# A change to a kernel

A Trainium2 kernel in raw Bass. Each change is traced through the code before it is run; then its result is given, and at the end why.

## The inputs

From the reference program:

~~~python
kernel_name = 'mk_gnn_resnorm_d1_gnn_r8_3df9fb'
_drawn_inputs = setup_inputs
def setup_inputs(seed: int=0):
    np.random.seed(seed)
    _w = jnp.asarray
    def _rec_inputs():
        import jax
        import jax.numpy as jnp
        _gk = jax.random.key(seed)
        x = -0.0006008 + 1.001 * jax.random.normal(jax.random.fold_in(_gk, 1), (6250, 128), jnp.float32)
        src = jax.random.randint(jax.random.fold_in(_gk, 2), (100000,), 0, 6250, jnp.int32)
        dst = jax.random.randint(jax.random.fold_in(_gk, 3), (100000,), 0, 6250, jnp.int32)
        _o = jnp.argsort(dst, stable=True)
        src = src[_o]
        dst = dst[_o]
        edge_attr_128 = 0.000167468 + 1.0002 * jax.random.normal(jax.random.fold_in(_gk, 11), (100000, 128), jnp.float32)
        return (x, src, dst, edge_attr_128)
    x, src, dst, edge_attr_128 = _rec_inputs()
    def _L0_gnn_setup():
        import jax, jax.numpy as jnp
        import numpy as np
        N_NODES = 2500
        N_EDGES = 40000
        D = 128
        LN_EPS = 1e-05
        key = jax.random.key(seed)
        k1, k2, k3, k4 = jax.random.split(key, 4)
        x = jax.random.normal(k1, (N_NODES, D), dtype=jnp.float32)
        edge_index = jax.random.randint(k2, (2, N_EDGES), 0, N_NODES, dtype=jnp.int64)
        edge_attr = jax.random.normal(k3, (N_EDGES, D), dtype=jnp.float32)
        W = jax.random.normal(k4, (3 * D, D), dtype=jnp.float32) / np.sqrt(3 * D)
        b = jnp.zeros((D,), dtype=jnp.float32)
        gamma = jnp.ones((D,), dtype=jnp.float32)
        beta = jnp.zeros((D,), dtype=jnp.float32)
        return {'x': x, 'edge_index': edge_index, 'edge_attr': edge_attr, 'W': W, 'b': b, 'gamma': gamma, 'beta': beta}
    _L0_gnn_all = _L0_gnn_setup()
    _L0_gnn_in = {k: v for k, v in _L0_gnn_all.items() if k in ('W', 'b', 'gamma', 'beta')}
    del _L0_gnn_all
    return {'x': x, 'src': src, 'dst': dst, 'edge_attr_128': edge_attr_128, 'L0_gnn_W': _L0_gnn_in['W'], 'L0_gnn_b': _L0_gnn_in['b'], 'L0_gnn_gamma': _L0_gnn_in['gamma'], 'L0_gnn_beta': _L0_gnn_in['beta']}
def setup_inputs(seed=0):
    import zlib
    import numpy as np
    out = dict(_drawn_inputs(seed))
    spreads = {'L0_gnn_b': (0.0, 0.1), 'L0_gnn_gamma': (1.0, 0.2), 'L0_gnn_beta': (0.0, 0.1)}
    factors = {}
    for name, (base, spread) in spreads.items():
        noise = np.random.default_rng([zlib.crc32(name.encode()), seed]).standard_normal(out[name].shape)
        drawn = base * np.exp(spread * noise) if base else spread * noise
        out[name] = jnp.asarray(drawn.astype(out[name].dtype))
    for name, factor in factors.items():
        out[name] = (out[name] * factor).astype(out[name].dtype)
    return out
~~~

## The kernel

This version passes the check below. Parts that the changes do not touch are left out, as marked.

~~~python
import concourse.bass as bass
from concourse import mybir
from contextlib import ExitStack
F32 = mybir.dt.float32
BF16 = mybir.dt.bfloat16
I32 = mybir.dt.int32
ALU = mybir.AluOpType
ACT = mybir.ActivationFunctionType
AX = mybir.AxisListType
P = 128
D = 128
LN_EPS = 1e-5
COLS = 8
GE = P * COLS
HALF = GE // 2
ROW = D + 1
RING = 4
UNIT = 256
UJ = UNIT // P
SJ = 2 * UJ
AHEAD = 3
LEAD = 22
HS_RING = 8
FETCH = 4
# ... lines 25 to 27 left out
WR = 3 * WN
DU = 7
DV = 8
DC = 16
def bass_gnn_resnorm(nc, x, src, dst, edge, W, b, gamma, beta, out):
    N = x.shape[0]
    E = src.shape[0]
    NB = -(-N // P)
    N_LAST = N - (NB - 1) * P
    NG = -(-E // GE)
    OVER = NG * GE - E
    C = NG * COLS
    BK = NB + 1
    NR = NG + 1
    NQ = -(-NB // 4)
    FUSED = 2 * NG - LEAD
    NLIST = 512
    W_MAX = NB * P - WN
# ... lines 46 to 72 left out
    with ctx:
        def sb(name, shape, dt=F32):
            return ctx.enter_context(nc.sbuf_tensor(name, shape, dt))
        def sem(name):
            return ctx.enter_context(nc.semaphore(name))
        def sems(name, n):
            return [sem(f"{name}{i}") for i in range(n)]
        bank = [ctx.enter_context(nc.psum_tensor(f"bank{i}", [P, 512], F32)) for i in range(8)]
# ... lines 81 to 84 left out
        ident = sb("ident", [P, P])
        ident_bf = sb("ident_bf", [P, P], BF16)
        minus_bf = sb("minus_bf", [P, P], BF16)
        before = sb("before", [P, P], BF16)
        not_before = sb("not_before", [P, P], BF16)
        ones_f = sb("ones_f", [P, P])
# ... lines 91 to 118 left out
        cnt = sb("cnt", [NR, BK])
        cum = sb("cum", [NR, BK])
# ... lines 121 to 132 left out
        fill = sb("fill", [P, UJ, ROW])
        x_in = sb("x_in", [P, NB, D])
        win_room = sb("win", [P, RING * D])
# ... lines 136 to 142 stand in the diff
        hs_low = [hs_room[:, k * SJ * ROW:(k + 1) * SJ * ROW].rearrange("p (j c) -> p j c", j=SJ) for k in range(HS_RING // 2)]
        pre_room = room[:, SUMS + TABA + HS:SUMS + TABA + HS + PRE]
# ... lines 145 to 159 stand in the diff
        put = small[0:NR, 0:2 * NB]
        fl_i = small[0:NR, 2 * NB:2 * NB + 2 * BK].bitcast(I32).rearrange("p (v b) -> p v b", v=2)
        at0 = 2 * NB + 2 * BK
        f_now = small[0:NR, at0:at0 + NB]
        n_new = small[0:NR, at0 + NB:at0 + 2 * NB]
        n_scan = small[0:NR, at0 + 2 * NB:at0 + 3 * NB]
        t_now = small[0:NR, at0 + 3 * NB:at0 + 3 * NB + 1]
# ... lines 167 to 170 left out
        only = small[:, at2:at2 + 4 * NB].rearrange("p (c b) -> p c b", c=4)
# ... lines 172 to 188 left out
        DM = DU * DC
# ... lines 190 to 205 left out
        hot = [hot_room[:, k * COLS * BK:(k + 1) * COLS * BK].rearrange("p (j b) -> p j b", j=COLS) for k in range(RING)]
        src_i = turn[:, 0:C].bitcast(I32)
        near_out = turn[0:NG, 2 * HALF:2 * HALF + HALF].bitcast(BF16)
        hi_i = turn[:, 2 * HALF + HALF:2 * HALF + HALF + C].bitcast(I32)
        prod = sb("prod", [P, COLS, BK])
        rank_f = sb("rank_f", [P, COLS])
        same = prod[:].rearrange("p j b -> p (j b)").bitcast(BF16)
# ... lines 213 to 220 stand in the diff
        junk_room = late[:, JUNK:JUNK + 2 * SJ * D]
        MORE_HS = JUNK + 2 * SJ * D
        hs_high = [late[:, MORE_HS + k * SJ * ROW:MORE_HS + (k + 1) * SJ * ROW].rearrange("p (j c) -> p j c", j=SJ) for k in range(HS_RING // 2)]
        hs = hs_low + hs_high
        assert MORE_HS + HS_RING // 2 * SJ * ROW <= NB * P
        junk = [junk_room[:, k * SJ * D:(k + 1) * SJ * D].rearrange("p (j d) -> p j d", j=SJ) for k in range(2)]
        b_rows = late[:, 0:RING * COLS * 3 * D // 2].bitcast(BF16).rearrange("p (k j c) -> p k j c", k=RING, j=COLS)
        b_part = late[:, 0:RING * COLS * 3 * D // 2].bitcast(BF16).rearrange("p (k j v d) -> p k j v d", k=RING, j=COLS, v=3)
# ... lines 229 to 242 stand in the diff
        ymv = y_small[:, NB * 6:NB * 8].rearrange("p (t c) -> p t c", t=NB)
        ystd = y_small[:, NB * 8:NB * 9]
        yrstd = y_small[:, NB * 9:NB * 10]
# ... lines 246 to 255 stand in the diff
        s_idx_in = sem("src_loaded")
        s_dst_in = sem("dst_loaded")
        s_w = sem("weights_loaded")
# ... lines 259 to 310 left out
        s_ar = sem("a_high_taken_off")
        s_amid = sem("a_mid_made")
        s_arr = sem("a_mid_taken_off")
# ... lines 314 to 319 stand in the diff
        eT_ready = sem("eT_copied")
        w_ready = sems("window_loaded", RING)
# ... lines 322 to 324 left out
        hot_made = sem("block_onehot_made")
        h_done = sem("edges_multiplied")
        rank_mm = sem("ranks_summed")
        rank_read = sem("ranks_read")
# ... lines 329 to 336 left out
        hs_ready = sems("hs_loaded", HS_RING)
        n_sel = sem("selectors_made")
# ... lines 339 to 346 left out
        n_o = sem("messages_summed")
        n_run = sem("runs_made")
# ... lines 349 to 358 left out
        f_out = sem("output_stored")
        FIRST_REPEATS = 14
# ... lines 361 to 367 stand in the diff
            return isinstance(n, int) and n + d < lim
        def group_trips(eng, step):
# ... lines 370 to 403 left out
        def hs_at(s, c, q, r, lag):
            if isinstance(s, int):
                m = s + lag
                if m < HS_TURN:
                    return m % HS_RING, m // HS_RING + 1
                return m % PAIRS, m // PAIRS + hs_base[m % PAIRS] + 1
            if r is None:
                k = (c + lag) % PAIRS
                return k, q + (c + lag) // PAIRS + (hs_base[k] + 1)
            return (c + lag) % HS_RING, r + ((c + lag) // HS_RING + 1)
        def hs_free(s, lag, drained):
# ... lines 415 to 423 stand in the diff
            return wide
        def trip_count(eng):
# ... lines 426 to 429 left out
        def slot(c, lag):
            return (c + lag) % RING
        block = ctx.enter_context(nc.Block())
        @block.sync
        def _(sp):
# ... lines 435 to 442 left out
            def load_edges(g, k):
                last = isinstance(g, int) and g == NG - 1
                sp.dma_start(e_sb[:, k, :].rearrange("p (h e) -> p h e", h=2), edge_last if last else edge_groups[g]).then_inc(e_ready[k], 16)
# ... lines 446 to 458 left out
            def fill_pad(bk):
                at = sp.value_load(pad_i[0:1, bk:bk + 1], min_val=0, max_val=E + NB * UNIT)
# ... lines 461 to 465 left out
            def load_pair(s, c, q, r, drained=False):
                kk, _ = hs_at(s, c, q, r, FETCH)
                at = entry(sp, regs, off_i, s + FETCH, E + NB * UNIT)
                free = hs_free(s, FETCH, drained)
                if free is not None:
                    sp.wait_ge(n_pre, free)
                for v in range(2):
                    sp.dma_start(hs[kk][:, v * UJ:(v + 1) * UJ, :],
                                 rows_ap[bass.ds(at[v], UNIT), :].rearrange("(p j) c -> p j c", j=UJ)).then_inc(hs_ready[kk], 16)
            with sp.If_eq(groups_without_window(sp), 0):
                def load_near(g, k):
                    sp.dma_start(near_bc[:, k, :], near.ap()[bass.ds(g, 1), :].rearrange("o e -> (o e)").partition_broadcast(P)).then_inc(n_ready[k], 16)
                def load_window(g, k):
                    for h in range(2):
                        at = sp.value_load(w_i[0:1, bass.ds(h * NG + g, 1)], min_val=0, max_val=3 * W_MAX)
                        sp.dma_start(win[0:WR, k, h, :], tabB_parts[bass.ds(at, WR), :]).then_inc(w_ready[k], 16)
                load_near(0, 0)
                for k in range(4):
                    sp.wait_ge(s_tab[k], 16 * (NQ // 4 + (k < NQ % 4)))
# ... lines 485 to 488 left out
                def step(g, k, u):
# ... lines 490 to 505 left out
                    for h in range(2):
# ... lines 507 to 515 left out
                        if s + FETCH == HS_RING // 2:
                            sp.wait_ge(s_am, NQ)
# ... lines 518 to 560 left out
        def _(pool):
# ... lines 562 to 615 left out
            for c in range(NCH):
                yc = y[:, c * CH:(c + 1) * CH, :]
                nc.gpsimd.tensor_tensor(yc, yc, gain[:].unsqueeze(1).to_broadcast([P, CH, D]), ALU.mult).then_inc(f_gain, 1)
        @block.tensor
        def _(pe):
# ... lines 621 to 627 left out
            def x_turn(q):
# ... lines 629 to 637 left out
                mm.then_inc(s_xt, 1)
            def b_mult(q):
# ... lines 640 to 646 left out
                mm.then_inc(s_bm, 1)
            def b_minus_high(q):
                n = min(4, NB - 4 * q)
                pe.wait_ge(s_bhi, q + 1)
                pe.matmul(bank[B_BANK[q % 4]][:, 0:n * D], minus_bf[:], b_st[:, q % 4, 0:n, 0, :], start=False, stop=False,
                          skip_group_check=True).then_inc(s_br, 1)
            def b_minus_mid(q):
                n = min(4, NB - 4 * q)
                pe.wait_ge(s_bmid, q + 1)
                pe.matmul(bank[B_BANK[q % 4]][:, 0:n * D], minus_bf[:], b_st[:, q % 4, 0:n, 1, :], start=False, stop=True,
                          skip_group_check=True).then_inc(s_brr, 1)
            def count_digits():
                pe.wait_ge(s_digit, 1)
                pe.wait_ge(s_col, 1)
                for t in range(C // DC):
                    mm = pe.matmul(bank[2][0:DM, 0:DV * DC], from_u[:, t, :, :].rearrange("p u c -> p (u c)"), has_v[:, :, t * DC:(t + 1) * DC],
                                   start=(t == 0), stop=(t == C // DC - 1))
                mm.then_inc(s_dcnt, 1)
            def count_columns(i):
# ... lines 666 to 668 left out
                for t in range(4 * i, min(4 * i + 4, C // DC)):
                    mm = pe.matmul(o[:, t % 4 * DV * DC:(t % 4 + 1) * DV * DC], from_u[:, t, :, :].rearrange("p u c -> p (u c)"),
                                   has_v[:, :, t * DC:(t + 1) * DC], start=True, stop=True)
                mm.then_inc(s_cc, 1)
            def add_columns():
                pe.wait_ge(s_ccr, NCC)
                pe.wait_ge(s_fold, 1)
                for c in range(DC):
                    mm = pe.matmul(bank[O_BANK][0:2 * DU, 0:C // DC * DV], fold[:, c, :, :].rearrange("p o u -> p (o u)"),
                                   by_col[:, :, :, c], start=(c == 0), stop=(c == DC - 1))
                mm.then_inc(s_pc, 1)
            def count_groups():
                pe.wait_ge(s_pt, 1)
                for v in range(DV):
                    mm = pe.matmul(bank[T_BANK][0:NG, v:DU * DV:DV], by_pair[:, v, :, :].rearrange("p t o -> p (t o)"), u_of,
                                   start=True, stop=True)
                mm.then_inc(s_cnt, 1)
            def sum_counts():
                pe.wait_ge(s_cnt_r, 1)
                pe.matmul(bank[T_BANK][0:NR, 0:BK], upto[0:NR, 0:NR], cnt[:], start=True, stop=True).then_inc(s_cum, 1)
# ... lines 689 to 691 left out
            for q in range(NQ):
# ... lines 693 to 703 left out
                if q == 10:
                    pe.wait_ge(s_spread, 1)
                    pe.matmul(bank[3][:, 0:DU * DV], ones_f[0:DM, :], spread.rearrange("p u v -> p (u v)"), start=True, stop=True).then_inc(s_tot, 1)
                    pe.wait_ge(s_win, 1)
                    pe.matmul(bank[2][:, 128:2 * NG + 130], ones_f[0:NG, :], w_diag[:], start=True, stop=True).then_inc(s_wbc, 1)
            b_minus_high(NQ - 1)
            b_minus_mid(NQ - 2)
            b_minus_mid(NQ - 1)
# ... lines 712 to 724 stand in the diff
            def turn_edges(g, k, u, h):
                if h == 0:
                    pe.wait_ge(e_ready[k], u * 16 + 16)
                if not below(2 * g + h, 0, 1):
                    pe.wait_ge(eT_ready, 2 * g + h)
                for t in range(4):
                    j = 4 * h + t
                    mm = pe.transpose(bank[E_BANK][:, t * P:(t + 1) * P], e_sb[:, k, j * D:(j + 1) * D], ident[:])
                mm.then_inc(e_turned, 1)
            def a_mult(q):
# ... lines 735 to 743 left out
                pe.matmul(bank[A_BANK + q % 2][:, 0:n * D].rearrange("p (t d) -> p t d", t=n), ones_f[0:1, :],
                          bc[0:1, :].unsqueeze(1).to_broadcast([1, n, D]), start=False, stop=False, skip_group_check=True).then_inc(s_am, 1)
            def a_minus_high(q):
                n = min(4, NB - 4 * q)
                pe.wait_ge(s_ahi, q + 1)
                pe.matmul(bank[A_BANK + q % 2][:, 0:n * D], minus_bf[:], tabA[:, 4 * q:4 * q + n, 0, :], start=False, stop=False,
                          skip_group_check=True).then_inc(s_ar, 1)
            def a_minus_mid(q):
                n = min(4, NB - 4 * q)
                pe.wait_ge(s_amid, q + 1)
                pe.matmul(bank[A_BANK + q % 2][:, 0:n * D], minus_bf[:], tabA[:, 4 * q:4 * q + n, 1, :], start=False, stop=True,
                          skip_group_check=True).then_inc(s_arr, 1)
            def turn_units():
                pe.wait_ge(s_l0, 1)
                pe.matmul(bank[T_BANK][0:1, 0:NR], t_now, ident[0:NR, 0:NR], start=True, stop=True).then_inc(s_lt, 1)
            def spread_places():
                pe.wait_ge(s_lr, 1)
                pe.matmul(bank[T_BANK][:, 0:NLIST], ones_f[0:1, :], r_row, start=True, stop=True)
                for c in range(4):
                    mm = pe.matmul(bank[O_BANK][:, c:c + 1], r_row[:, c * P:(c + 1) * P], ones_f[0:1, 0:1], start=True, stop=True)
                mm.then_inc(s_lb, 1)
            def pick_rows():
                pe.wait_ge(s_l1, 1)
                for c in range(4):
                    mm = pe.matmul(bank[T_BANK][:, c * 2 * NB:(c + 1) * 2 * NB], chosen[:, c * P:(c + 1) * P], put, start=True, stop=True)
                mm.then_inc(s_l2, 1)
            def turn_entries():
                pe.wait_ge(s_l3, 1)
                for v in range(2):
                    for c in range(4):
# ... lines 774 to 799 stand in the diff
                if jj == 0:
                    pe.wait_ge(n_selTc, s + 2)
                    if not below(s, 1, 2):
                        pe.wait_ge(n_pre, s)
                for part in range(3):
                    mm = pe.matmul(bank[A_BANK + b2][:, jj * D:(jj + 1) * D], selT[b2][:, jj * P:(jj + 1) * P],
                                   tabA[:, bass.ds(at[jj // UJ], 1), part, :], start=(part == 0), stop=(part == 2))
                if jj == SJ - 1:
                    mm.then_inc(n_a, 1)
# ... lines 809 to 811 left out
            with pe.If_eq(groups_without_window(pe), 0):
# ... lines 813 to 818 left out
                def edge_tile(g, k, h, t):
# ... lines 820 to 829 left out
                    mm = pe.matmul(o, pick_t, win[0:WR, k, h, :], start=False, stop=(t == 3), skip_group_check=True)
                    if t == 3:
                        mm.then_inc(h_done, 1)
                ranks(0, 0)
                def step(g, k, u):
                    for h in range(2):
                        s, c, q, r = pair_of(g, h)
                        if not below(s, 1, 0):
                            if below(s, 0, 0):
                                pe.wait_ge(s_list, 1)
                                pe.wait_ge(s_alo, NQ)
                            at = entry(pe, regs, blk_i, s + 1, NB - 1)
                        summing, selecting = not below(s, -2, 0), not below(s, 1, 0)
                        if g > 0:
                            turn_edges(g, k, u, h)
                        elif h == 0:
                            first_edges(0)
                            first_edges(1)
                        t = 2 * g + h
# ... lines 849 to 866 stand in the diff
                        edge_tile(g, k, h, 3)
                        if selecting:
                            for jj in range(1, SJ):
                                select_tile(s, c, at, jj)
# ... lines 871 to 891 left out
            with pe.Else():
# ... lines 893 to 909 left out
                def step(g, k, u):
                    for h in range(2):
# ... lines 912 to 919 left out
                        for t in range(4):
                            mm = pe.matmul(bank[H_BANK + h][:, t * D:(t + 1) * D], eT[h][:, t * P:(t + 1) * P], wc[:, 2, :],
                                           start=True, stop=True)
                        mm.then_inc(h_done, 1)
                group_trips(pe, step)
                def step(s, c, q, r, on):
                    if on(1):
                        at = entry(pe, regs, blk_i, s + 1, NB - 1)
                    if on(-2):
                        sum_pair(s, c)
                    if on(1):
                        turn_selectors(s, c)
                        select_a(s, c, at)
# ... lines 933 to 935 left out
            def step(s, c, q, r, on):
                if on(1):
# ... lines 938 to 944 stand in the diff
            for c in range(NCH):
                lo, mid, hi = c * CH, c * CH + 4, (c + 1) * CH
                first, second = [bank[k] for k in Y_BANKS[c % 2]]
                if c >= 2:
                    pe.wait_ge(f_add, 2 * c - 2)
                pe.matmul(first[:], ident[:], x_in[:, lo:mid, :], start=True, stop=False)
# ... lines 951 to 953 left out
                pe.matmul(second[:, 0:(hi - mid) * D], ident[:], y2[:, mid:hi, :], start=False, stop=True).then_inc(f_px, 1)
        @block.scalar
        def _(act):
# ... lines 957 to 995 left out
            def stage_rows(g, k, h):
                act.wait_ge(h_done, 2 * g + h + 1)
                nc.scalar.copy(stage[:, k, 4 * h:4 * h + 4, 0:D],
                               bank[H_BANK + h][:].rearrange("p (t d) -> p t d", t=4)).then_inc(st_ready, 1)
# ... lines 1000 to 1014 left out
            def copy_selT(s, c):
# ... lines 1016 to 1019 left out
                nc.scalar.copy(selT[b2], turned).then_inc(n_selTc, 1)
# ... lines 1021 to 1028 left out
            def roots(s, c):
                b2 = c % 2
                act.wait_ge(n_ssq, s + 1)
                nc.scalar.activation(std[:, b2, :], ssq[:, b2, :], ACT.Sqrt, bias=eps128[:]).then_inc(n_std, 1)
# ... lines 1033 to 1101 left out
        def _(dve):
            chain = [0]
            def link(ins):
                chain[0] += 1
                ins.then_inc(s_dve, 1)
                dve.wait_ge(s_dve, chain[0])
# ... lines 1108 to 1200 left out
            nc.vector.tensor_tensor(spread, u_step.unsqueeze(2).to_broadcast([DM, DU, DV]),
                                    col_counts.unsqueeze(1).to_broadcast([DM, DU, DV]), ALU.mult).then_inc(s_spread, 1)
# ... lines 1203 to 1214 left out
            nc.vector.tensor_tensor(start[:], end_at[:], room_of[:], ALU.subtract).then_inc(s_base, 1)
# ... lines 1216 to 1219 left out
            def block_onehot(g, k, numbers):
                if not below(g, 0, RING):
                    dve.wait_ge(rank_mm, g - 2)
                nc.vector.tensor_tensor(hot[k], numbers.unsqueeze(1).to_broadcast([P, COLS, BK]),
                                        hi_bf[:, bass.ds(g * COLS, COLS)].unsqueeze(2).to_broadcast([P, COLS, BK]),
                                        ALU.is_equal).then_inc(hot_made, 1)
# ... lines 1226 to 1230 left out
            nc.vector.scalar_tensor_tensor(bc[:], vecs[:, 0, :], b_mean[:], sgn[:], ALU.subtract, ALU.mult).then_inc(s_bias, 1)
# ... lines 1232 to 1239 left out
            def copy_columns(i):
                n = min(4 * i + 4, C // DC) - 4 * i
                dve.wait_ge(s_cc, i + 1)
                nc.vector.tensor_copy(by_col[:, 4 * i:4 * i + n, :, :].rearrange("p t v c -> p (t v c)"),
                                      bank[COUNT_BANK[i % 2]][0:DM, 0:n * DV * DC]).then_inc(s_ccr, 1)
# ... lines 1245 to 1250 left out
            def read_counts():
                link(nc.vector.memset(cnt[:], 0.0))
                dve.wait_ge(s_cnt, 1)
                nc.vector.tensor_copy(cnt[0:NG, :], bank[T_BANK][0:NG, 0:BK]).then_inc(s_cnt_r, 1)
            QUARTER = (NG - FIRST_REPEATS) // 2
            blocks_ps = bank[A_BANK][:, 0:QUARTER * COLS].rearrange("p (g j) -> p g j", j=COLS)
            def blocks_to_psum(part):
                lo = FIRST_REPEATS + part * QUARTER
                dve.wait_ge(s_blo, NQ)
# ... lines 1260 to 1270 left out
            def list_rows():
# ... lines 1272 to 1276 left out
                link(nc.vector.scalar_tensor_tensor(f_now, more[0:NR, :], is_end[0:NR, :], fl_i[:, 0, 0:NB], ALU.mult, ALU.add))
                nc.vector.tensor_reduce(t_now, f_now, AX.X, ALU.add).then_inc(s_l0, 1)
                with nc.allow_low_precision(reason="integers below 2**24"):
                    nc.vector.tensor_reduce(t_old, fl_i[:, 1, 0:NB], AX.X, ALU.add)
                link(nc.vector.tensor_tensor(n_new, f_now, fl_i[:, 1, 0:NB], ALU.subtract))
                link(nc.vector.tensor_tensor_scan(n_scan, n_new, n_new, 0.0, ALU.add, ALU.bypass))
# ... lines 1283 to 1288 stand in the diff
                nc.vector.memset(behind[:, 0:1], 0.0)
                link(nc.vector.scalar_tensor_tensor(missing, bank[T_BANK][0:1, FIRST_FULL - 1:FIRST_FULL - 1 + STEPS], -4.0,
                                                    by_four[:, :, 0], ALU.add, ALU.subtract))
# ... lines 1292 to 1306 left out
            def list_groups():
# ... lines 1308 to 1310 left out
                nc.vector.scalar_tensor_tensor(chosen, bank[T_BANK][0:NR, 0:NLIST], t_old, below_end, ALU.is_ge, ALU.mult).then_inc(s_l1, 1)
# ... lines 1312 to 1324 left out
            def list_tables():
                dve.wait_ge(s_l4, 1)
                nc.vector.tensor_copy(blk_i, bank[T_BANK][0:1, :].rearrange("o (s v) -> o s v", v=2))
                nc.vector.tensor_copy(off_i, bank[O_BANK][0:1, :].rearrange("o (s v) -> o s v", v=2)).then_inc(s_list, 1)
            def clear_sums(i):
                lo, hi = i * NB // 4, (i + 1) * NB // 4
                nc.vector.memset(sums[:, lo:hi, :], 0.0).then_inc(s_ready, 1)
# ... lines 1332 to 1342 stand in the diff
                    dve.wait_ge(pos_ready, g)
                nc.vector.tensor_reduce(rank_f[:], prod[:], AX.X, ALU.add).then_inc(rank_sum, 1)
            def positions(g, k, u):
                dve.wait_ge(rank_sum, g + 1)
                if not below(g, 0, RING):
# ... lines 1348 to 1360 stand in the diff
                if not below(s, 0, 2):
                    dve.wait_ge(n_ssq, s - 1)
                    dve.wait_ge(n_msg, s - 1)
                nc.vector.tensor_tensor(pre[b2], bank[A_BANK + b2][:].rearrange("p (j d) -> p j d", j=SJ),
                                        hs[kk][:, :, 0:D], ALU.add).then_inc(n_pre, 1)
            def root_inverse(s, c):
# ... lines 1367 to 1370 left out
                nc.vector.reciprocal(rstd[:, b2, :], std[:, b2, :]).then_inc(n_rs, 1)
            def messages(s, c):
                b2 = (c - 1) % 2
                dve.wait_ge(n_rs, s)
                if not below(s, -1, 2):
                    dve.wait_ge(n_o, s - 2)
                for j in range(SJ):
# ... lines 1378 to 1388 stand in the diff
            dve.wait_ge(s_wi, 1)
            with dve.If_eq(groups_without_window(dve), 0):
                def dst_selectors(g, k, u):
                    dve.wait_ge(n_ready[k], u * 16 + 16)
# ... lines 1393 to 1399 stand in the diff
                def step(g, k, u):
                    last = isinstance(g, int) and g == NG - 1
                    k1, u1 = slot(k, 1), u + (k + 1) // RING
                    for h in range(2):
                        s, c, q, r = pair_of(g, h)
                        if not below(s, -3, 0):
                            at = entry(dve, regs, blk_i, s - 3, NB - 1)
                            add_run(s, c, at, 0)
                        if not below(s, -1, 0):
                            root_inverse(s, c)
                        if not below(s, -3, 0):
# ... lines 1411 to 1418 stand in the diff
                            if not last:
                                dst_selectors(g + 1, k1, u1)
                        elif not last:
# ... lines 1422 to 1433 stand in the diff
                        for i in range(2 * t, min(2 * t + 2, NCC)):
                            copy_columns(i)
# ... lines 1436 to 1458 left out
                    if 2 * g == LIST_AT + 8:
                        list_tables()
                        dve.wait_ge(s_list, 1)
                        nc.vector.tensor_copy(iota_ps, iota_row[:]).then_inc(s_iota_ps, 1)
                        dve.wait_ge(s_iota_ps, 1)
                every_group(step)
            with dve.Else():
                chain_fused, chain[0] = chain[0], after_setup
                dve.wait_ge(dst_t, 1)
                for q in range(4):
                    dve.wait_ge(s_tab[q], 16 * (NQ // 4 + (q < NQ % 4)))
# ... lines 1470 to 1490 left out
                list_entries()
                list_tables()
# ... lines 1493 to 1499 stand in the diff
                    last = isinstance(g, int) and g == NG - 1
                    k1, u1 = slot(k, 1), u + (k + 1) // RING
# ... lines 1502 to 1508 stand in the diff
                        kk = (k + 2) % RING
                        if not below(g, 2, RING):
                            dve.wait_ge(b_ready[kk], (u + (k + 2) // RING) * 16 * COLS)
                        dst_numbers(g + 2, kk)
# ... lines 1513 to 1530 left out
                def step(s, c, q, r, on):
                    if on(-3):
                        at = entry(dve, regs, blk_i, s - 3, NB - 1)
# ... lines 1534 to 1542 left out
                    if on(2):
                        selectors(s, c, q, r, iota_row[:])
                pair_trips(dve, step)
            def step(s, c, q, r, on):
                if on(-3):
                    at = entry(dve, regs, blk_i, s - 3, NB - 1)
# ... lines 1549 to 1559 stand in the diff
                    selectors(s, c, q, r, iota_row[:])
            drain_trips(dve, trip_count(dve), step)
            for c in range(NCH + 1):
# ... lines 1563 to 1577 left out
                if c > 0:
# ... lines 1579 to 1581 left out
                    nc.vector.scalar_tensor_tensor(yshift[:, lo:hi], ymv[:, lo:hi, 0], -1.0, yrstd[:, lo:hi],
                                                   ALU.mult, ALU.mult).then_inc(f_sc, 1)
# ... lines 1584 to 1608 left out
~~~

## The check

Each version is built for the chip and then run in the instruction-level simulator with its race detector on. The run must end, and the outputs must be finite and agree with the reference within bounds. A version can fail by a data race, a semaphore race, a deadlock, NaN or inf, wrong values, a read of memory that it has not written, or a refusal by the build. The simulator fills memory that was never written with NaN and refuses most reads of bytes that still belong to an earlier tile. The race detector takes semaphore waits and drains, with what follows from them, as order. Queue order serves between TensorE's matmuls and transposes, except in the row-tile case below; on another engine it does not order a compute instruction's write after an earlier compute instruction's read, whatever the distance. It also counts as data races, when nothing orders them, two engines on one PSUM bank and 32-partition quadrant, reads included; two matmuls from different row tiles of one tiling mode into one bank and quadrant; and two Pool instructions in which different Q7 cores both read or both write the same 16 partitions, the cores being counted from each operand's start partition. A wait on an engine's compute instruction covers its earlier compute instructions. Most reads of SBUF or PSUM bytes last written under another tensor's name are refused, padding included.

## Change 1, to the kernel above

~~~diff
--- before.py
+++ after.py
@@ -136,7 +136,8 @@
         w_sb = win_room[:, 0:3 * D].rearrange("p (t d) -> p t d", t=3)
         win = win_room[:].bitcast(BF16).rearrange("p (k h d) -> p k h d", k=RING, h=2)
         SUMS, TABA, HS, PRE = NB * ROW, NB * 3 * D // 2, HS_RING // 2 * SJ * ROW, 2 * SJ * D
-        room = sb("room", [P, BK * C // 2])
+        FOLD = SUMS + TABA + HS + PRE + 512
+        room = sb("room", [P, FOLD + DC * DU + DU + 2])
         sums = room[:, 0:SUMS].rearrange("p (t c) -> p t c", t=NB)
         tabA = room[:, SUMS:SUMS + TABA].bitcast(BF16).rearrange("p (t v d) -> p t v d", t=NB, v=3)
         hs_room = room[:, SUMS + TABA:SUMS + TABA + HS]
@@ -145,15 +146,12 @@
         pre = [pre_room[:, k * SJ * D:(k + 1) * SJ * D].rearrange("p (j d) -> p j d", j=SJ) for k in range(2)]
         selT_room = room[:, SUMS + TABA + HS + PRE:SUMS + TABA + HS + PRE + 512].bitcast(BF16)
         selT = [selT_room[:, k * SJ * P:(k + 1) * SJ * P] for k in range(2)]
-        assert SUMS + TABA + HS + PRE + 512 <= BK * C // 2
         by_col = room[0:DU * DC, SUMS + TABA:SUMS + TABA + C * DV // 2].bitcast(BF16).rearrange("p (t v c) -> p t v c", v=DV, c=DC)
         assert C * DV // 2 <= HS + PRE + 512
         by_pair = room[0:2 * DU, SUMS + TABA:SUMS + TABA + DV * NG].rearrange("p (v t o) -> p v t o", v=DV, o=2)
-        FOLD = SUMS + TABA + HS + PRE + 512
         fold = room[0:DU * DC, FOLD:FOLD + DC * DU].bitcast(BF16).rearrange("p (c o u) -> p c o u", c=DC, o=2)
         u_of = room[0:2 * DU, FOLD + DC * DU:FOLD + DC * DU + DU]
         parity = room[0:2 * DU, FOLD + DC * DU + DU:FOLD + DC * DU + DU + 2]
-        assert FOLD + DC * DU + DU + 2 <= BK * C // 2
         chosen = hs_room[0:NR, 0:NLIST]
         below_end = hs_room[0:NR, NLIST:2 * NLIST]
         small = hs_room[:, 2 * NLIST:4 * NLIST]
@@ -213,8 +211,10 @@
         pos_idx = sb("pos_idx", [P, RING, COLS], I32)
         late = sb("late", [P, NB * P])
         xT = late
-        sel = [late[:, k * SJ * P:(k + 1) * SJ * P].rearrange("p (j n) -> p j n", j=SJ) for k in range(RING)]
-        sel_top = [late[:, k * SJ * P:(k + 1) * SJ * P].bitcast(BF16).rearrange("p (j n h) -> p j n h", j=SJ, h=2)[:, :, :, 1] for k in range(RING)]
+        sel_more = sb("sel_more", [P, SJ * P])
+        sel_flat = [late[:, k * SJ * P:(k + 1) * SJ * P] for k in range(RING)] + [sel_more[:]]
+        sel = [r.rearrange("p (j n) -> p j n", j=SJ) for r in sel_flat]
+        sel_top = [r.bitcast(BF16).rearrange("p (j n h) -> p j n h", j=SJ, h=2)[:, :, :, 1] for r in sel_flat]
         MSG = RING * SJ * P
         msg_room = late[:, MSG:MSG + 2 * SJ * ROW].rearrange("p (k j c) -> p k j c", k=2, j=SJ)
         JUNK = MSG + 2 * SJ * ROW
@@ -229,14 +229,14 @@
         b_whole = turn[:, 2 * HALF:2 * HALF + HALF].rearrange("p (j d) -> p j d", j=4)
         dst_i = near_bc[:].rearrange("p k e -> p (k e)").bitcast(I32)[:, 0:C]
         dst_idx = sb("dst_idx", [P, RING, COLS], I32)
-        ssq = sb("ssq", [P, 2, SJ])
-        std = sb("std", [P, 2, SJ])
-        rstd = sb("rstd", [P, 2, SJ])
+        SCALES = MORE_HS + HS_RING // 2 * SJ * ROW
+        ssq, std, rstd = [late[:, SCALES + 2 * SJ * k:SCALES + 2 * SJ * (k + 1)].rearrange("p (v j) -> p v j", v=2) for k in range(3)]
+        assert SCALES + 6 * SJ <= NB * P
         CH = 7
         NCH = NB // CH
         ACT_CHUNKS = (1, 2, 4, 5)
         STD_LAG = 2
-        Y_BANKS = ((0, 1), (3, 4))
+        Y_BANKS = ((1, 2), (3, 4))
         y = sums[:, :, 0:D]
         y_small = p1[:, NB * D:NB * (D + 11)]
         ystat = y_small[:, 0:NB * 6].rearrange("p (t c) -> p t c", t=NB)
@@ -246,10 +246,11 @@
         yshift = y_small[:, NB * 10:NB * 11]
         B_BANK = (6, 7, 0, 1)
         E_BANK, H_BANK, T_BANK, A_BANK, O_BANK = 1, 2, 4, 5, 7
-        ranks_ps = bank[0][:, 0:BK]
+        ranks_early = bank[0][:, 0:BK]
+        ranks_ps = bank[T_BANK][:, 384:384 + BK]
         turned = bank[T_BANK][:].bitcast(BF16)[:, 0:SJ * P]
         iota_ps = bank[T_BANK][:, 256:256 + P]
-        o_ps = [bank[k][:, 0:2 * ROW].rearrange("p (v c) -> p v c", v=2) for k in (O_BANK, H_BANK)]
+        o_ps = [bank[k][:, 0:2 * ROW].rearrange("p (v c) -> p v c", v=2) for k in (O_BANK, 0)]
         s_iota = sem("iotas_made")
         s_zero = sem("pool_constants_made")
         s_const = sem("dve_constants_made")
@@ -314,6 +315,7 @@
         s_alo = sem("a_low_made")
         s_ready = sem("summing_rooms_cleared")
         s_iota_ps = sem("iota_in_psum")
+        s_rbase = sem("rank_bases_made")
         s_turn = sem("pool_turns")
         e_ready = sems("e_loaded", RING)
         e_turned = sem("e_turned")
@@ -361,7 +363,8 @@
         COUNT_BANK = (7, 4)
         NCC = -(-(C // DC) // 4)
         FOLD_AT, A_AT, LIST_AT = (NCC + 1) // 2, 7, 8
-        assert A_AT + NQ <= LEAD - 2 and LIST_AT + 10 <= LEAD - FETCH and FOLD_AT < LIST_AT
+        RANKS_AT = LIST_AT // 2 + 6
+        assert 2 * RANKS_AT <= LEAD and A_AT + NQ <= LEAD - 2 and LIST_AT + 10 <= LEAD - FETCH and FOLD_AT < LIST_AT
         U0 = 5
         U1 = (NG - 1) // RING - 1
         def below(n, d, lim):
@@ -415,9 +418,16 @@
             ring = PAIRS if drained else HS_RING
             return None if below(s, lag, ring) else s + (lag - ring + 1)
         def o_at(s, c, lag):
-            if isinstance(s, int):
-                return (s + lag) % 2 if s + lag >= FUSED - 2 else 0
-            return (c + lag) % 2
+            return (s + lag) % 2 if isinstance(s, int) else (c + lag) % 2
+        SEL_RING = RING + 1
+        SEL_TURN = (FUSED - 2) // (RING * SEL_RING) * (RING * SEL_RING)
+        def sel_at(s, c, lag, fused):
+            if fused and s + lag < SEL_TURN:
+                return (s + lag) % SEL_RING
+            return (c + lag) % RING
+        def sel_free(s, lag, fused):
+            ring = SEL_RING if fused and s + lag < SEL_TURN + RING else RING
+            return None if below(s, lag, ring) else s + (lag + 1 - ring)
         def groups_without_window(eng):
             wide = eng.alloc_register("wide_groups")
             eng.reg_load(wide, w_i[0:1, 2 * NG:2 * NG + 1])
@@ -712,13 +722,23 @@
             pe.wait_ge(s_blo, NQ)
             pe.wait_ge(s_base, 1)
             pe.wait_ge(s_wi, 1)
-            pe.matmul(ranks_ps, ones_f[0:1, :], start[0:1, :], start=True, stop=False, skip_group_check=True)
+            pe.matmul(ranks_early, ones_f[0:1, :], start[0:1, :], start=True, stop=False, skip_group_check=True)
             def ranks(g, k):
                 pe.wait_ge(hot_made, g + 1)
                 if not below(g, 0, 1):
                     pe.wait_ge(rank_read, g)
                     for j in range(COLS):
-                        pe.matmul(ranks_ps, not_before[:], hot[slot(k, -1)][:, j, :], start=False, stop=False, skip_group_check=True)
+                        pe.matmul(ranks_early, not_before[:], hot[slot(k, -1)][:, j, :], start=False, stop=False, skip_group_check=True)
+                for j in range(COLS):
+                    mm = pe.matmul(ranks_early, before[:], hot[k][:, j, :], start=False, stop=(j == COLS - 1), skip_group_check=True)
+                mm.then_inc(rank_mm, 1)
+            def ranks_from_base(g, k):
+                pe.wait_ge(hot_made, g + 1)
+                pe.wait_ge(rank_read, g)
+                if g == RANKS_AT:
+                    pe.wait_ge(s_rbase, 1)
+                    pe.wait_ge(s_iota_ps, 1)
+                pe.matmul(ranks_ps, ident[0:NG, g:g + 1].to_broadcast([NG, P]), cum[0:NG, :], start=True, stop=False, skip_group_check=True)
                 for j in range(COLS):
                     mm = pe.matmul(ranks_ps, before[:], hot[k][:, j, :], start=False, stop=(j == COLS - 1), skip_group_check=True)
                 mm.then_inc(rank_mm, 1)
@@ -774,26 +794,25 @@
                         mm = pe.matmul(bank[(T_BANK, O_BANK)[v]][0:1, c * P:(c + 1) * P], ent[:, v, c:c + 1], ident[:], start=True, stop=True)
                 mm.then_inc(s_l4, 1)
             regs = [pe.alloc_register(f"pe_blk{v}") for v in range(2)]
-            def sum_tile(s, c, jj, drained=False):
-                kk, o = slot(c, -2), o_ps[o_at(s, c, -2) if drained else 0]
+            def sum_tile(s, c, jj, fused=False):
+                kk, o = sel_at(s, c, -2, fused), o_ps[o_at(s, c, -2)]
                 if jj == 0:
                     pe.wait_ge(n_msg, s - 1)
-                    lag = 3 if drained and not (isinstance(s, int) and s < FUSED + 2) else 2
-                    if not below(s, -2, 1):
-                        pe.wait_ge(n_run, 2 * (s - lag))
-                mm = pe.matmul(o[:, jj // UJ, :], sel[kk][:, jj, :], msg_room[:, kk % 2, jj, :],
+                    if not below(s, -3, 1):
+                        pe.wait_ge(n_run, 2 * (s - 3))
+                mm = pe.matmul(o[:, jj // UJ, :], sel[kk][:, jj, :], msg_room[:, o_at(s, c, -2), jj, :],
                                start=(jj % UJ == 0), stop=(jj % UJ == UJ - 1))
                 if jj == SJ - 1:
                     mm.then_inc(n_o, 1)
-            def sum_pair(s, c, drained=False):
+            def sum_pair(s, c):
                 for jj in range(SJ):
-                    sum_tile(s, c, jj, drained)
-            def turn_selectors(s, c):
+                    sum_tile(s, c, jj)
+            def turn_selectors(s, c, fused=False):
                 pe.wait_ge(n_sel, s + 2)
                 if not below(s, 1, 1):
                     pe.wait_ge(n_selTc, s + 1)
                 for j in range(SJ):
-                    mm = pe.transpose(turned[:, j * P:(j + 1) * P], sel_top[slot(c, 1)][:, j, :], ident_bf[:])
+                    mm = pe.transpose(turned[:, j * P:(j + 1) * P], sel_top[sel_at(s, c, 1, fused)][:, j, :], ident_bf[:])
                 mm.then_inc(n_selT, 1)
             def select_tile(s, c, at, jj):
                 b2 = (c + 1) % 2
@@ -849,18 +868,22 @@
                         if A_AT < t <= A_AT + NQ:
                             a_minus_high(t - A_AT - 1)
                         if summing:
-                            sum_tile(s, c, 0)
-                            sum_tile(s, c, 1)
+                            sum_tile(s, c, 0, True)
+                            sum_tile(s, c, 1, True)
                         if selecting:
-                            turn_selectors(s, c)
-                        if h == 0 and not (isinstance(g, int) and g == NG - 1):
+                            pe.wait_ge(n_sel, s + 2)
+                        if h == 0 and g + 1 < RANKS_AT:
                             ranks(g + 1, slot(k, 1))
+                        elif h == 0 and g + 1 < NG:
+                            ranks_from_base(g + 1, slot(k, 1))
+                        if selecting:
+                            turn_selectors(s, c, True)
                         edge_tile(g, k, h, 0)
                         if summing:
-                            sum_tile(s, c, 2)
+                            sum_tile(s, c, 2, True)
                         edge_tile(g, k, h, 1)
                         if summing:
-                            sum_tile(s, c, 3)
+                            sum_tile(s, c, 3, True)
                         edge_tile(g, k, h, 2)
                         if selecting:
                             select_tile(s, c, at, 0)
@@ -938,7 +961,7 @@
                     at = entry(pe, regs, blk_i, s + 1, NB - 1)
                     turn_selectors(s, c)
                 if on(-2):
-                    sum_pair(s, c, True)
+                    sum_pair(s, c)
                 if on(1):
                     select_a(s, c, at)
             drain_trips(pe, trip_count(pe), step)
@@ -1283,6 +1306,8 @@
                 link(nc.vector.scalar_tensor_tensor(put[:, 0:NB], n_scan, t_old, n_new, ALU.add, ALU.subtract))
                 link(nc.vector.tensor_tensor(f_now, fl_i[:, 1, 0:NB], put[:, 0:NB], ALU.subtract))
                 nc.vector.scalar_tensor_tensor(put[:, NB:2 * NB], f_now, float(UNIT), start[0:NR, 0:NB], ALU.mult, ALU.add)
+                link(nc.vector.tensor_tensor(cum[:], cum[:], cnt[:], ALU.subtract))
+                nc.vector.tensor_tensor(cum[:], cum[:], start[0:NR, :], ALU.add).then_inc(s_rbase, 1)
             def list_places():
                 by_four = iota_list[0:1, 0:4 * STEPS].rearrange("o (k w) -> o k w", w=4)
                 dve.wait_ge(s_lt, 1)
@@ -1332,11 +1357,11 @@
             def number_messages():
                 nc.vector.memset(msg_room[:, :, :, D:ROW], 1.0).then_inc(s_ready, 1)
                 dve.wait_ge(s_ready, 5)
-            def rank_products(g, k):
+            def rank_products(g, k, counted):
                 dve.wait_ge(rank_mm, g + 1)
                 if not below(g, 0, 1):
                     dve.wait_ge(rank_sum, g)
-                nc.vector.tensor_tensor(prod[:], hot[k], ranks_ps.unsqueeze(1).to_broadcast([P, COLS, BK]), ALU.mult).then_inc(rank_read, 1)
+                nc.vector.tensor_tensor(prod[:], hot[k], counted.unsqueeze(1).to_broadcast([P, COLS, BK]), ALU.mult).then_inc(rank_read, 1)
             def rank_sums(g):
                 dve.wait_ge(rank_read, g + 1)
                 if not below(g, 0, 1):
@@ -1348,13 +1373,13 @@
                     dve.wait_ge(st_free[k], u * 16 * COLS)
                 nc.vector.tensor_tensor(pos_idx[:, k, :], rank_f[:], dup[:, bass.ds(g * COLS, COLS)], ALU.add).then_inc(pos_ready, 1)
             regs = [dve.alloc_register(f"dve_blk{v}") for v in range(2)]
-            def add_run(s, c, at, v, drained=False):
+            def add_run(s, c, at, v):
                 if v == 0:
                     dve.wait_ge(n_o, s - 2)
                 if not (v == 0 and below(s, -3, 1)):
                     dve.wait_ge(n_run, 2 * (s - 3) + v)
                 yb = sums[:, bass.ds(at[v], 1), :].squeeze(1)
-                nc.vector.tensor_tensor(yb, yb, o_ps[o_at(s, c, -3) if drained else 0][:, v, :], ALU.add).then_inc(n_run, 1)
+                nc.vector.tensor_tensor(yb, yb, o_ps[o_at(s, c, -3)][:, v, :], ALU.add).then_inc(n_run, 1)
             def add_pair(s, c, q, r):
                 b2, kk = c % 2, hs_at(s, c, q, r, 0)[0]
                 dve.wait_ge(n_a, s + 1)
@@ -1378,11 +1403,11 @@
                     a = nc.vector.scalar_tensor_tensor(msg_room[:, b2, j, 0:D], pre[b2][:, j, :], rstd[:, b2, j:j + 1],
                                                        floor[:], ALU.mult, ALU.max)
                 a.then_inc(n_msg, 1)
-            def selectors(s, c, q, r, numbers):
-                kk, hk = slot(c, 2), hs_at(s, c, q, r, 2)
+            def selectors(s, c, q, r, numbers, fused=False):
+                kk, hk, free = sel_at(s, c, 2, fused), hs_at(s, c, q, r, 2), sel_free(s, 2, fused)
                 dve.wait_ge(hs_ready[hk[0]], hk[1] * 32)
-                if not below(s, 2, RING):
-                    dve.wait_ge(n_o, s + 3 - RING)
+                if free is not None:
+                    dve.wait_ge(n_o, free)
                 nc.vector.tensor_tensor(sel[kk], numbers.unsqueeze(1).to_broadcast([P, SJ, P]),
                                         hs[hk[0]][:, :, D].unsqueeze(2).to_broadcast([P, SJ, P]), ALU.is_equal).then_inc(n_sel, 1)
             after_setup = chain[0]
@@ -1393,7 +1418,7 @@
                     if not below(g, 0, 2):
                         dve.wait_ge(h_done, 2 * g - 2)
                     nc.vector.tensor_scalar(hot_dT[k % 2], near_bc[:, k, :], third[:], None, ALU.is_equal).then_inc(hdt_made, 1)
-                rank_products(0, 0)
+                rank_products(0, 0, ranks_early)
                 rank_sums(0)
                 positions(0, 0, 0)
                 dst_selectors(0, 0, 0)
@@ -1411,8 +1436,6 @@
                             add_run(s, c, at, 1)
                         if not below(s, -1, 0):
                             messages(s, c)
-                        if h == 1 and not last:
-                            rank_products(g + 1, k1)
                         if not below(s, 0, 0):
                             add_pair(s, c, q, r)
                         if h == 0:
@@ -1422,12 +1445,14 @@
                             rank_sums(g + 1)
                         if not below(s, 1, 0):
                             dve.wait_ge(n_selTc, s + 2)
+                        if h == 0 and not last:
+                            rank_products(g + 1, k1, ranks_early if g + 1 < RANKS_AT else ranks_ps)
                         if h == 0 and g + 2 < NG:
                             block_onehot(g + 2, slot(k, 2), iota_ps[:, 0:BK] if 2 * g > LIST_AT + 8 else iota_blk[:])
                         if s + 2 == 0:
                             dve.wait_ge(s_am, NQ)
                         if not below(s, 2, 0):
-                            selectors(s, c, q, r, iota_ps)
+                            selectors(s, c, q, r, iota_ps, True)
                         if h == 1 and not last:
                             positions(g + 1, k1, u1)
                         t = 2 * g + h
@@ -1493,7 +1518,7 @@
                 for i in range(4):
                     clear_sums(i)
                 dve.wait_ge(s_list, 1)
-                rank_products(0, 0)
+                rank_products(0, 0, ranks_early)
                 rank_sums(0)
                 positions(0, 0, 0)
                 def step(g, k, u):
@@ -1502,7 +1527,7 @@
                     if not (isinstance(g, int) and g + 2 >= NG):
                         block_onehot(g + 2, slot(k, 2), iota_blk[:])
                     if not last:
-                        rank_products(g + 1, k1)
+                        rank_products(g + 1, k1, ranks_early)
                         rank_sums(g + 1)
                         positions(g + 1, k1, u1)
                     if not (isinstance(g, int) and g + 2 >= NG):
@@ -1549,11 +1574,11 @@
                 if on(0):
                     add_pair(s, c, q, r)
                 if on(-3):
-                    add_run(s, c, at, 0, True)
+                    add_run(s, c, at, 0)
                 if on(-1):
                     root_inverse(s, c)
                 if on(-3):
-                    add_run(s, c, at, 1, True)
+                    add_run(s, c, at, 1)
                 if on(-1):
                     messages(s, c)
                 if on(2):
~~~

### Trace

1. The diff in order.
- `room` shrinks to `FOLD + DC*DU + DU + 2` and two asserts go.
- `sel` gets a fifth slot, `sel_more`.
- `ssq`, `std`, `rstd` move into `late` at `SCALES`.
- `Y_BANKS` becomes (1,2),(3,4).
- `ranks_early` is bank 0 and `ranks_ps` is bank 4, columns 384 on. `o_ps` is banks 7 and 0.
- `s_rbase`, `RANKS_AT`, `o_at`, `sel_at` and `sel_free` are new or rewritten.
- PE gains `ranks_from_base`. `sum_tile` alternates banks everywhere. An `n_sel` wait precedes the ranks.
- DVE rewrites `cum` in `list_rows` and moves `rank_products` from h=1 to h=0.

2. Sizes. NB=49, NG=98, C=784, BK=50, NR=99, FUSED=174. SUMS=6321, TABA=9408, HS=2064 and PRE=1024, so FOLD=19329 and `room`=19450 words, against 19600 before. All printed views end by 19450. `sel_more` adds 512 words, for a net growth of about 1.4 KB. In `late`, MSG=2048, JUNK=3080, MORE_HS=4104 and SCALES=6168, ending at 6192 of 6272. `b_rows` ends at 6144. No printed view overlaps the scales except `xT`.

3. Does a scale write hit `xT` while PE still reads it? DVE waits `s_am >= NQ` before the first selectors. The first `n_pre` follows that on DVE, and the sums of squares follow `n_pre`. The last `a_mult` has therefore finished. The tensor name is `late` for both.

4. Selector ring. SEL_TURN = 172//20*20 = 160.
- m=4 uses slot 4, and m=5 uses slot 0 with `n_o >= 1`, so sum 0 is done.
- m=159 uses slot 4.
- m=160 uses slot 0. Its previous user is 155, ring is 5, and the wait is `n_o >= 156`.
- m=163 uses slot 3. Its previous user is 158, and the wait is 159.
- m=164 uses slot 0. Its previous user is 160, ring is 4, and the wait is 161.

This needs c congruent to s mod 4. `pair_of` is left out, but `hs_at` uses c and m interchangeably. The drain starts with selectors(176) and reads sums from 172, all above 160, so both sides use mod 4. The Else branch uses mod 4 from the start.

5. Summing banks. Sum m uses bank 7 (even) or bank 0 (odd). At step s, PE sums m=s-2 after `n_run >= 2*(s-3)`, which is 2(m-1), so add m-2 has finished. s=3 needs no wait; s=4 waits 2, which is add 0. DVE reads m=s-3 after `n_o >= s-2`, while PE may fill the other bank. `msg_room` parity matches `messages`' `(c-1)%2`.

6. Bank 0 handover. RANKS_AT = 8//2+6 = 10. The last `ranks_early` matmuls are for group 9, at t=16, and DVE reads them at g=8. Bank 0's first sum is m=1 at s=3, t=25, long after PE waited on `rank_read`. In the Else branch the pair trips come after the last rank read, through `n_msg`.

7. Can PE's rank matmuls in bank 4 collide with readers? The PSUM page of the Trainium skill says that any two engines on one bank and quadrant collide, whatever the columns, so columns 384:434 give no safety. The PE order at step s is: wait `n_sel >= s+2`, ranks, transposes of s+1. The DVE order is: wait `n_selTc >= s+2`, `rank_products`, `block_onehot`, selectors(s+2).
- At s=0 (t=22, g=11), PE waits `n_sel >= 2`. That covers selectors(1) at t=21 and every earlier DVE read, `rank_products(11)` and `block_onehot(12)` included.
- Selectors(1) itself follows DVE's wait `n_selTc >= 1`, so ACT's copy 0 is done.
- DVE's next bank 4 read waits `n_selTc >= 2`, after PE's ranks and transposes and ACT's copy 1.
- The same pattern holds for all later s.

8. Bank 4 before selecting. At t=18 (g=9), PE waits `hot_made >= 11`, `rank_read >= 10`, `s_rbase` and `s_iota_ps`. The last comes at the end of DVE's g=8, after `list_tables`. DVE's `block_onehot(11)` reads `iota_ps`, but `rank_products(10)` before it waits `rank_mm >= 11`. At t=20, PE waits `hot_made >= 12`, which covers that read. DVE then waits `rank_mm >= 12` before its next ones. At t=21, PE waits `n_sel >= 1`. No gap is found.

9. Written bits in bank 4. The PSUM page says a transpose clears the bank's bits, which would break an open group. `ranks_from_base` issues the base matmul with start=True and its eight additions back to back, with no transpose inside. Clearing bits leaves `turned` and `iota_ps` data intact.

10. Values. The old rank was start plus all earlier groups' counts plus `before`. The new base selects row g through the identity column: `cum - cnt + start`. With `upto` inclusive, as its name says, that is the same number. `upto`'s construction is left out. Row and column bounds are 98 and 50. The base operands are both fp32 and the additions bf16. `cnt` and `start` are complete, the second `cum` write follows a link, and earlier reads of `cum` on DVE are covered by the preceding linked `f_now`. Both branches are taken to run the same `list_rows`, so chain counts agree.

11. Deadlock. DVE at (g,0) now waits `rank_mm >= g+2`. PE at (g,0) needs `hot_made >= g+2` and `rank_read >= g+1`, both from DVE (g-1,0), plus `n_sel` from step s-1. PE's sums need `n_msg >= s-1` and `n_run` from step s-1. In early steps only `a_minus_high` sits before the ranks, and its source appears to belong to the step before. At g=97 neither side issues a rank.

12. `prod` now stays live from h=0 to `rank_sums` at h=1. `same` is a view of it. Could a repeat computation in the tail of an h=0 step overwrite it? The users of `same` and lines 1436 to 1458 are left out; the printed lines show no such write. `rank_sums` waits `rank_read`, and the next `rank_products` waits `rank_sum`.

13. Output banks. Chunk 0 takes banks 1 and 2 with no wait. Their last readers are the eT copies and `stage_rows`. PE's drain waits on later ACT `n_selTc` increments cover those. The unwaited last sum reads lie in banks 7 and 0, which Y avoids. Chunk 1 takes 3 and 4. Bank 4's last DVE read, selectors(175), is covered by `n_sel >= 176`.

14. Weighing: no printed line yields a fault. The riskiest new access is the rank group in bank 4 beside ACT and DVE reads, closed by `pe.wait_ge(n_sel, s + 2)` before the ranks and by DVE's `n_selTc` wait before `rank_products`. The longer life of `prod` rests partly on hidden lines. The forecast is a pass.

Verdict before the run: it passes the check (chance of passing: 71 in 100).

### Result

The version passed the check. It also gave the right result on a Trainium2 chip.

## Why change 1 passed

A near version failed with a data race:

~~~text
PsumBankConflict: PSUM bank conflict (core 0): DVE READ(bank0) and the earlier PE WRITE(bank0) both use PSUM bank 0, partitions 0-31, and nothing orders them: the earlier instruction is PE instruction #8061 and engine DVE is only synchronized with PE instructions through #8060.
Prior Instruction I-34823 :  PE Matmult out=[dt.float32@bank0_set:[[512, 128], [1, 512]]] in=[dt.float32@x_in_set:[[6272, 128], [1, 512]], dt.float32@ident_set:[[128, 128], [1, 128]]] start_tensor_calc=True stop_tensor_calc=False tile_size=(128, 128) tile_position=(0, 0) 
[cut]
~~~

From that version to this one:

~~~diff
--- before.py
+++ after.py
@@ -237,5 +237,5 @@
         ACT_CHUNKS = (1, 2, 4, 5)
         STD_LAG = 2
-        Y_BANKS = ((0, 1), (3, 4))
+        Y_BANKS = ((1, 2), (3, 4))
         y = sums[:, :, 0:D]
         y_small = p1[:, NB * D:NB * (D + 11)]
~~~

The easiest place to break is the hand-over from the run sums to the output stage. The change moves the second summing bank, which only the drain used before, from `H_BANK` (bank 2) to bank 0: `for k in (O_BANK, 0)`. At the end of the drain, DVE's `add_run` still reads those banks. For chunk 0's first matmuls the printed output code has no wait on such reads, because `f_add` is awaited only under `if c >= 2:`. So, with no such wait, chunk 0's pair in `Y_BANKS` has to avoid both summing banks.

`Y_BANKS = ((1, 2), (3, 4))` does that, since the sums use 7 and 0. Banks 1 and 2 last held edge transposes and edge products. ACT reads bank 2 in `stage_rows`, and later `n_selTc` waits on PE cover ACT's earlier work.

The near version kept `((0, 1), (3, 4))`. Its message names a PE write to bank 0 with `x_in_set` and `ident_set`, which matches `pe.matmul(first[:], ident[:], x_in[:, lo:mid, :], ...)`. That write is PE #8061, while DVE is synchronized only through #8060. The DVE instruction is not printed; it is likely the last odd `add_run`. Before the change bank 0 was free there, because the sums used 7 and 2. The deciding rule, two engines on one bank and quadrant with nothing ordering them, comes from the message and the PSUM page of the Trainium skill.

The trace in hindsight. The forecast was right. Step 13 decided it: it notes that chunk 0 starts with no wait and that the unwaited sum reads lie in banks 7 and 0, "which Y avoids". Step 14 nevertheless ranked the bank 4 rank group as riskiest; the near run puts the narrow margin at bank 0.

Step 11 is false in "only `a_minus_high` sits before the ranks": for g > 0, `turn_edges` also comes first and waits on `eT_ready`, plus `e_ready[k]` at h == 0. The step s = -1 (t = 21, h = 1) issues no ranks, but its waits `pe.wait_ge(s_list, 1)` and `pe.wait_ge(s_alo, NQ)` stand in PE's stream before the ranks at t = 22.

The passing run settles the doubts about deadlock, about `prod` living on to `rank_sums`, and about `upto` for the tested inputs. Steps 4, 10 and 12 rested partly on left-out lines; step 11 also guessed at a source.

To carry over. When a change moves a PSUM accumulator to another bank, check which later stage first writes that bank without a wait on the accumulator's last reader, here the first output chunk after the drain.
